# A change to a kernel

A Trainium2 kernel in raw Bass. Each change is traced through the code before it is run; then its result is given, and at the end why.

## The inputs

The reference program's inputs, by name, type and shape:

~~~text
x: float32 [128, 128, 256]
ctx_1024: float32 [128, 128, 256]
mask_1x1xSxS2_ik1: int32 [1, 1, 128, 128]
L0_attn_Wq: float32 [256, 256]
L0_attn_bq: float32 [256]
L0_attn_Wk: float32 [256, 256]
L0_attn_bk: float32 [256]
L0_attn_Wv: float32 [256, 256]
L0_attn_bv: float32 [256]
L0_attn_Wo: float32 [256, 256]
L0_attn_bo: float32 [256]
L0_xattn_wq_w: float32 [256, 256]
L0_xattn_wq_b: float32 [256]
L0_xattn_wk_w: float32 [256, 256]
L0_xattn_wk_b: float32 [256]
L0_xattn_wv_w: float32 [256, 256]
L0_xattn_wv_b: float32 [256]
L0_xattn_wo_w: float32 [256, 256]
L0_xattn_wo_b: float32 [256]
L0_ffn_W_fc: float32 [1024, 256]
L0_ffn_ln_w: float32 [1024]
L0_ffn_ln_b: float32 [1024]
L0_ffn_W_proj: float32 [256, 1024]
~~~

## The kernel

This version passes the check below. Parts that the changes do not touch are left out, as marked.

~~~python
from contextlib import ExitStack
import concourse.bass as bass
from concourse import mybir
F32, F16, BF16, I32 = mybir.dt.float32, mybir.dt.float16, mybir.dt.bfloat16, mybir.dt.int32
ALU = mybir.AluOpType
ACT = mybir.ActivationFunctionType
AX = mybir.AxisListType
P = 128
B, S, D = 128, 128, 256
H = 16
HD = D // H
F = 1024
G = 4
NG = B // G
T = G * S
KT = D // P
FT = F // P
# ... lines 18 to 20 left out
QUADS = H // 4
VW = 32
# ... lines 23 to 29 left out
HI, LO = 0, 1
# ... lines 31 to 53 left out
        self.mhalf = sb("mhalf", [P, G])
# ... lines 55 to 58 left out
        self.cntW = sb("cntW", [P, 1])
        self.mfloor = sb("mfloor", [P, 1])
def allocators(nc, stack, program):
    sb = lambda name, shape, dt=F32: stack.enter_context(nc.sbuf_tensor(name, shape, dt))
    ps = lambda name, shape, dt=F32: stack.enter_context(nc.psum_tensor(name, shape, dt))
    sem = lambda name: program.enter_context(nc.semaphore(name))
    return sb, ps, sem
def wait(engine, sem, count):
    if not isinstance(count, int) or count > 0:
        engine.wait_ge(sem, count)
def decoder_layer_kernel(nc, ins, out):
    x2_dram = nc.dram_tensor("x2_scratch", (B, S, D), F32, kind="Internal").ap()
    with ExitStack() as stack:
        sb, _, _ = allocators(nc, stack, stack)
        sh = Shared(sb)
# ... lines 74 to 76 left out
def setup(nc, program, ins, sh):
    WT, wfcT, wpT, bcol, boB, lnwB, c2B = sh.WT, sh.wfcT, sh.wpT, sh.bcol, sh.boB, sh.lnwB, sh.c2B
    ident, ident16, identb, mhalf = sh.ident, sh.ident16, sh.identb, sh.mhalf
    maskB4, maskBT4, maskcT, cntW, mfloor = sh.maskB4, sh.maskBT4, sh.maskcT, sh.cntW, sh.mfloor
    with ExitStack() as stack:
        sb, ps, sem = allocators(nc, stack, program)
# ... lines 83 to 97 left out
        bank = ps("setup_bank", [P, 8, 512])
# ... lines 99 to 108 left out
        with nc.Block() as block:
# ... lines 110 to 119 left out
            def _(act):
# ... lines 121 to 131 left out
                for n in range(8):
                    act.wait_ge(w_T, n + 1)
                    nc.scalar.activation(WT[:, n, HI], bank[:, n, :].rearrange("p (k o) -> p k o", k=KT),
                                         ACT.Copy, scale=WS).then_inc(w_hi, 1)
            @block.gpsimd
            def _(pool):
# ... lines 138 to 140 left out
                nc.gpsimd.memset(mhalf[:, :], -0.5).then_inc(zeroed, 1)
                nc.gpsimd.memset(sh.eps[:, :], LN_EPS).then_inc(zeroed, 1)
# ... lines 143 to 146 left out
            @block.vector
            def _(dve):
                dve.wait_ge(total_done, 1)
                nc.vector.tensor_scalar(thr[:, :], bank[:, 7, 0:2], 1.0 / (F * D), GAMMA_EPS, ALU.mult, ALU.add).then_inc(gamma_done, 1)
                dve.wait_ge(gamma_done, 1)
                nc.vector.tensor_scalar(nthr[:, :], thr[:, :], -0.5, None, ALU.mult).then_inc(thr_done, 1)
                dve.wait_ge(thr_done, 1)
                nc.vector.tensor_scalar(thr[:, :], thr[:, :], 0.5, None, ALU.mult).then_inc(thr_done, 1)
# ... lines 155 to 157 left out
                for n in range(2):
                    dve.wait_ge(neg_done, n + 1)
                    nc.vector.scalar_tensor_tensor(fnat[:, n], fnat[:, n], thr[:, n:n + 1], neg[:, n],
                                                   ALU.is_gt, ALU.subtract).then_inc(tern_done, 1)
                for n in range(8):
                    dve.wait_ge(w_hi, n + 1)
                    nc.vector.scalar_tensor_tensor(WT[:, n, LO].rearrange("p k o -> p (k o)"), bank[:, n, :], WS,
                                                   WT[:, n, HI].rearrange("p k o -> p (k o)"),
                                                   ALU.mult, ALU.subtract).then_inc(w_lo, 1)
                dve.wait_ge(small_in, 16 * NSMALL)
                nc.vector.tensor_scalar(bcol[:, :, :], bcol[:, :, :], WS, None, ALU.mult).then_inc(scaled, 1)
                for c in range(2 * KT):
                    last = nc.vector.tensor_copy(bvB[:, HI, c], bv_col[:, c:c + 1].broadcast_to([P, P]))
                last.then_inc(bv_split, 1)
                dve.wait_ge(bv_split, 1)
                for c in range(2 * KT):
                    last = nc.vector.tensor_tensor(bvB[:, LO, c], bv_col[:, c:c + 1].broadcast_to([P, P]), bvB[:, HI, c], ALU.subtract)
# ... lines 175 to 178 left out
                for kt in range(KT):
                    dve.wait_ge(f_T, kt + 1)
                    nc.vector.tensor_copy(wfcT[:, kt].rearrange("p (a h) -> p a h", a=2), bank[:, 2 * kt:2 * kt + 2, :]).then_inc(f_out, 1)
                dve.wait_ge(f_T, KT + 1)
                nc.vector.tensor_copy(wpT[:, :, :].rearrange("p (a t) d -> p a (t d)", a=4), bank[:, 4:8, :]).then_inc(f_out, 1)
                nc.vector.tensor_copy(wpT32[:, :, :].rearrange("p (a t) d -> p a (t d)", a=4), bank[:, 4:8, :]).then_inc(f_out, 1)
                dve.wait_ge(c2_mm, 1)
                nc.vector.tensor_copy(c2B[:, :], bank[:, 0, 0:D]).then_inc(c2_done, 1)
                dve.wait_ge(bo_mm, 1)
                nc.vector.scalar_tensor_tensor(boB[:, :, :].rearrange("p n d -> p (n d)"), bank[:, 2, :], 1.0 / WS,
                                               boB[:, :, :].rearrange("p n d -> p (n d)"), ALU.mult, ALU.add).then_inc(bo_done, 1)
# ... lines 190 to 194 left out
                nc.vector.tensor_reduce(cntW[:, :], maskc[:, :], AX.X, ALU.add).then_inc(cnt_done, 1)
                for n in range(4):
                    nc.vector.tensor_scalar(maskB4[:, n], maskc[:, :], NEG, None, ALU.mult)
                dve.wait_ge(cnt_done, 1)
                nc.vector.tensor_scalar(mfloor[:, :], cntW[:, :], 0.0, NEG, ALU.is_le, ALU.mult).then_inc(cnt_done, 1)
                dve.wait_ge(cnt_done, 2)
                nc.vector.tensor_scalar(mfloor[:, :], mfloor[:, :], MASKED * HD ** 0.5 * SHIFT, None, ALU.add).then_inc(cnt_done, 1)
                nc.vector.tensor_scalar(cntW[:, :], cntW[:, :], WS, None, ALU.mult).then_inc(cnt_done, 1)
                dve.wait_ge(m_T, 1)
                nc.vector.tensor_copy(maskcT[:, :], bank[:, 1, 0:S]).then_inc(m_out, 1)
                for n in range(G):
                    nc.vector.tensor_scalar(maskBT4[:, n], bank[:, 1, 0:S], NEG, None, ALU.mult).then_inc(m_out, 1)
            @block.tensor
            def _(pe):
                pe.wait_ge(consts, 3)
                pe.wait_ge(abs_done, 2)
                nc.tensor.matmul(bank[:, 7, 0:2], ones[:, :], asum[:, :], start=True, stop=True).then_inc(total_done, 1)
                pe.wait_ge(gamma_done, 1)
                pe.wait_ge(w_in, 16 * 8)
                for n in range(8):
                    for mt in range(KT):
                        for kt in range(KT):
                            last = nc.tensor.transpose(bank[:, n, kt * D + mt * P:kt * D + (mt + 1) * P],
# ... lines 218 to 223 left out
                for kt in range(KT):
                    for t in range(FT):
                        last = nc.tensor.transpose(bank[:, 2 * kt + t // 4, (t % 4) * P:(t % 4 + 1) * P],
                                                   fc[:, t, kt * P:(kt + 1) * P], ident[:, :])
                    last.then_inc(f_T, 1)
                for t in range(FT):
                    for m in range(KT):
                        o = (t % 2) * D + m * P
                        last = nc.tensor.transpose(bank[:, 4 + t // 2, o:o + P], pj[:, m, t * P:(t + 1) * P], ident[:, :])
# ... lines 233 to 235 left out
                for t in range(FT):
                    last = nc.tensor.matmul(bank[:, 0, 0:D], lnbB[:, t], wpT32[:, t], start=(t == 0), stop=(t == FT - 1))
                last.then_inc(c2_mm, 1)
                pe.wait_ge(bv_split, 2)
                for n, wo in enumerate((SO, XO)):
                    for m, (a, wp) in enumerate(SPLITS):
                        for kt in range(KT):
                            last = nc.tensor.matmul(bank[:, 2, n * D:(n + 1) * D], bvB[:, a, n * KT + kt], WT[:, wo, wp, kt],
                                                    start=(m == 0 and kt == 0), stop=(m == 2 and kt == KT - 1))
                last.then_inc(bo_mm, 1)
                pe.wait_ge(mc_done, 1)
                nc.tensor.transpose(bank[:, 1, 0:S], maskc[:, :], ident[:, :]).then_inc(m_T, 1)
class Chain:
    def __init__(self, name, sb, ps, sem, first_weight):
        n = name
# ... lines 251 to 257 stand in the diff
        self.ve = sb(n + "_ve", [P, G])
        self.rstd = sb(n + "_rstd", [P, G])
        self.xn = sb(n + "_xn", [P, G, D])
        self.xb = sb(n + "_xb", [P, G, D])
        self.xhl = sb(n + "_xhl", [P, 2, KT, T], F16)
        self.qk = sb(n + "_qk", [P, 4, KT, T], F16)
        self.stk = sb(n + "_stk", [P, 2, FT // 2, KT, T], F16)
        self.vals = sb(n + "_vals", [P, G, H, VW])
        self.prob = sb(n + "_prob", [P, 2, 4, T])
        self.oT = self.qk[:, :, :, :].rearrange("p a k t -> p (a k t)").bitcast(F32).rearrange("p (q t) -> p q t", q=QUADS)
        self.mx = sb(n + "_mx", [P, G * H])
        self.negm = sb(n + "_negm", [P, G * H], F16)
        self.negmT = sb(n + "_negmT", [H, T], F16)
        self.rec = sb(n + "_rec", [P, QUADS, G * 4])
        self.att = sb(n + "_att", [P, G, D])
        self.ahl = sb(n + "_ahl", [P, 2, KT, T], F16)
        self.bk = ps(n + "_bk", [P, 4, 512])
# ... lines 275 to 278 left out
        self.var_ready = sem(n + "_var_ready")
        self.rstd_ready = sem(n + "_rstd_ready")
        self.xn_ready = sem(n + "_xn_ready")
        self.xb_ready = sem(n + "_xb_ready")
        self.xT_ready = sem(n + "_xT_ready")
        self.xhi_ready = sem(n + "_xhi_ready")
        self.xlo_ready = sem(n + "_xlo_ready")
        self.qk_mm = sem(n + "_qk_mm")
        self.qk_hi = sem(n + "_qk_hi")
        self.qk_lo = sem(n + "_qk_lo")
        self.v_mm = sem(n + "_v_mm")
        self.v_ready = sem(n + "_v_ready")
# ... lines 291 to 300 left out
        self.o_out = sem(n + "_o_out")
        self.oT_ready = sem(n + "_oT_ready")
        if self.cross:
            self.den_ready = sem("cross_den_ready")
        self.rec_ready = sem(n + "_rec_ready")
        self.ao_ready = sem(n + "_ao_ready")
        self.aT_ready = sem(n + "_aT_ready")
        self.ahi_ready = sem(n + "_ahi_ready")
        self.alo_ready = sem(n + "_alo_ready")
        self.op_mm = sem(n + "_op_mm")
        self.op_out = sem(n + "_op_out")
        self.y_ready = sem(n + "_y_ready")
def attention(nc, program, ins, sh, x2_dram):
    x_groups = ins.x.rearrange("(n b) s d -> n s b d", b=G)
    ctx_groups = ins.ctx.rearrange("(n b) s d -> n s b d", b=G)
    x2_groups = x2_dram.rearrange("(n b) s d -> n s b d", b=G)
    with ExitStack() as stack:
        sb, ps, sem = allocators(nc, stack, program)
        slf = Chain("self", sb, ps, sem, 0)
        crs = Chain("cross", sb, ps, sem, 4)
        cin = sb("ctx_in", [P, G, D])
# ... lines 322 to 331 stand in the diff
        c_loaded, cT_ready, chi_ready, clo_ready = sem("c_loaded"), sem("cT_ready"), sem("chi_ready"), sem("clo_ready")
        earg_ready, ew_ready, ecnt_ready = sem("earg_ready"), sem("ew_ready"), sem("ecnt_ready")
        u_mm, ue_ready, stored = sem("u_mm"), sem("ue_ready"), sem("stored")
        def present(g):
            return g if not isinstance(g, int) or 0 <= g < NG else None
        def step(slot, i):
            slot(crs, slf, present(i - 1), present(i), present(i + 1), present(i))
            slot(slf, crs, present(i + 1), present(i - 1), present(i), present(i + 2))
        def steps(engine, slot):
            for i in range(-2, 2):
                step(slot, i)
            with engine.Fori(2, NG - 2) as i:
                step(slot, i)
            for i in range(NG - 2, NG + 1):
                step(slot, i)
        def out_bank(ch, qd):
            return ch.bk[:, 2, :] if qd == QUADS - 1 else (slf if ch.cross else crs).bk[:, 2 + qd % 2, :]
# ... lines 349 to 356 stand in the diff
                sp.dma_start(ch.stk[to:to + HD, :, j // 2], ch.qk[rows, parts]).then_inc(ch.stacked, 16)
        def sp_slot(sp, y, x, att, tail, proj, norm):
            if proj is not None and present(proj + 1) is not None:
                if x.cross:
                    ctx_group = ctx_groups[proj + 1]
                    sp.wait_ge(cT_ready, proj + 1)
                    sp.dma_start(cin[:, :, :], ctx_group).then_inc(c_loaded, 16)
                else:
                    x_group = x_groups[proj + 1]
# ... lines 366 to 378 stand in the diff
                    wait(pool, stored, 16 * tail)
                else:
                    wait(pool, crs.xb_ready, tail)
                pool.wait_ge(x.op_out, tail + 1)
                y_out = yout if x.cross else crs.src
                nc.gpsimd.tensor_tensor(y_out[:, :, :], x.att[:, :, :], x.xb[:, :, :], ALU.add).then_inc(x.y_ready, 1)
            if proj is not None:
                pool.wait_ge(x.xn_ready, proj + 1)
# ... lines 387 to 428 stand in the diff
                    act.activation(ew[:, :, :].rearrange("p b h -> p (b h)"), earg[:, :], ACT.Exp, scale=HD ** -0.5).then_inc(ew_ready, 1)
                act.wait_ge(y.mT_ready, att + 1)
                wait(act, y.m_in, 32 * att)
                act.activation(y.negmT[:, :], y.bk[0:H, 0, 0:T // 2].bitcast(F16), ACT.Copy).then_inc(y.mT_out, 1)
                act.wait_ge(y.mT_out, att + 1)
                for r in range(2):
# ... lines 435 to 449 stand in the diff
                    if n % 4 == 0 and qd > 1:
                        act.wait_ge(y.pv_done, 4 * att + qd - 1)
                    act.wait_ge(y.st_mm, 16 * att + n + 1)
                    act.activation(y.prob[:, qd % 2, n % 4], y.bk[:, n % 4, :], ACT.Exp, scale=EXP_SCALE).then_inc(y.exp_done, 1)
# ... lines 454 to 463 stand in the diff
            dve.wait_ge(ch.s_mm, 8 * g + m + 1)
            o = 2 * (m % 2)
            dve.tensor_reduce(ch.mx[:, 8 * m:8 * m + 8].rearrange("p (j r) -> p r j", r=2),
# ... lines 467 to 488 stand in the diff
                              ALU.mult).then_inc(ch.ao_ready, 1)
        def dve_slot(y, x, att, tail, proj, norm):
            dve = nc.vector
            def maxima(*eights):
                if att is not None:
# ... lines 494 to 525 stand in the diff
                    dve.tensor_scalar(y.negm[:, :], y.mx[:, :], sh.mfloor[:, :], -1.0 / SHIFT, ALU.max, ALU.mult).then_inc(y.negm_ready, 1)
                    dve.wait_ge(y.negm_ready, att + 1)
# ... lines 528 to 540 stand in the diff
            if norm is not None:
                if y.cross:
                    dve.wait_ge(slf.y_ready, norm + 1)
                else:
                    dve.wait_ge(slf.loaded, 16 * norm + 16)
                for b in range(G):
                    dve.bn_stats(y.stats[:, b], y.src[:, b]).then_inc(y.stats_done, 1)
                dve.wait_ge(y.stats_done, 4 * norm + 4)
                dve.memset(held[:, :], 0.0)
                for b in range(G):
                    last = dve.bn_aggr(y.mv[:, b], y.stats[:, b])
                last.then_inc(y.moments, 1)
                dve.wait_ge(y.moments, norm + 1)
                dve.tensor_scalar(y.ve[:, :], y.mv[:, :, 1], LN_EPS, None, ALU.add).then_inc(y.var_ready, 1)
            if norm is not None:
                dve.wait_ge(y.rstd_ready, norm + 1)
                for b in range(G):
                    last = dve.tensor_scalar(y.xn[:, b], y.src[:, b], y.mv[:, b, 0:1], y.rstd[:, b:b + 1],
                                             ALU.subtract, ALU.mult)
                last.then_inc(y.xn_ready, 1)
            if att is not None:
                for qd in range(QUADS - 1):
                    dve.wait_ge(y.pv_done, 4 * att + qd + 1)
                    dve.tensor_copy(y.oT[:, qd], out_bank(y, qd)).then_inc(y.o_out, 1)
                    if qd:
                        dve_normalise(dve, y, att, qd - 1)
                dve_normalise(dve, y, att, QUADS - 2)
        def tile_product(ch, bank, w, tile, moving):
            for n, (a, wp) in enumerate(SPLITS):
                for kt in range(KT):
                    last = nc.tensor.matmul(ch.bk[:, bank, :], sh.WT[:, w, wp, kt, tile * P:(tile + 1) * P], moving[:, a, kt, :],
                                            start=(n == 0 and kt == 0), stop=(n == 2 and kt == KT - 1))
            return last
        def token_product(ch, bank, w, b, tokens):
            for n, (a, wp) in enumerate(SPLITS):
                for kt in range(KT):
                    last = nc.tensor.matmul(ch.bk[:, bank, (b % 2) * D:(b % 2 + 1) * D], tokens[:, a, kt, b * S:(b + 1) * S],
                                            sh.WT[:, w, wp, kt, :], start=(n == 0 and kt == 0), stop=(n == 2 and kt == KT - 1))
            return last
        def turn(ch, bank, src):
            for kt in range(KT):
                for b in range(G):
                    last = nc.tensor.transpose(ch.bk[:, bank + kt, b * S:(b + 1) * S], src[:, b, kt * P:(kt + 1) * P], sh.ident[:, :])
            return last
        def pe_scores(pe, ch, g, m):
            b, eight = divmod(m, 2)
            if m == 0:
                pe.wait_ge(ch.stacked, 16 * STACK_DMAS * (g + 1))
                pe.wait_ge(ch.v_ready, 2 * g + 2)
            if m > 1:
                pe.wait_ge(ch.max_done, 8 * g + m - 1)
            if ch.cross:
                for r in range(2):
                    pe.matmul(ch.bk[:, 2 * (m % 2) + r, :], sh.identb[:, :], sh.maskB4[:, :, :], start=True, stop=False, skip_group_check=True)
            for j in range(4):
                for r in range(2):
                    rows = slice(HALF * r, HALF * r + STACK)
                    last = pe.matmul(ch.bk[:, 2 * (m % 2) + r, j * S:(j + 1) * S], ch.stk[rows, 0, j, eight, b * S:(b + 1) * S],
                                     ch.stk[rows, 1, j, eight, b * S:(b + 1) * S], start=not ch.cross, stop=True, skip_group_check=True)
            last.then_inc(ch.s_mm, 1)
        def pe_shifted(pe, ch, g, n):
            if n == 0:
# ... lines 603 to 607 left out
            if ch.cross:
                pe.matmul(ch.bk[:, n % 4, :], sh.identb[:, :], sh.maskBT4[:, :, :], start=True, stop=False, skip_group_check=True)
            rows = slice(HALF * (n % 2), HALF * (n % 2 + 1))
            for b in range(G):
                last = pe.matmul(ch.bk[:, n % 4, b * S:(b + 1) * S], ch.stk[rows, 1, n // 2 % 4, n // 8, b * S:(b + 1) * S],
                                 ch.stk[rows, 0, n // 2 % 4, n // 8, b * S:(b + 1) * S], start=not ch.cross, stop=True, skip_group_check=True)
            last.then_inc(ch.st_mm, 1)
        def pe_values(pe, ch, g, qd):
            pe.wait_ge(ch.exp_done, 16 * g + 4 * qd + 4)
            if qd == 2:
                pe.wait_ge(ch.o_out, 4 * g + 1)
            for b in range(G):
                for jq in range(4):
                    last = pe.matmul(out_bank(ch, qd)[32 * jq:32 * jq + VW, b * S:(b + 1) * S], ch.vals[:, b, 4 * qd + jq, :],
                                     ch.prob[:, qd % 2, jq, b * S:(b + 1) * S], start=True, stop=True, skip_group_check=True)
            last.then_inc(ch.pv_done, 1)
        def pe_turn_outputs(pe, ch, g, qd):
            pe.wait_ge(ch.o_out, 4 * g + qd + 1)
            for b in range(G):
                last = pe.transpose(turned_bank(ch, qd)[:, b * S:(b + 1) * S], ch.oT[:, qd, b * S:(b + 1) * S], sh.ident[:, :])
            last.then_inc(ch.oT_ready, 1)
        def pe_slot(y, x, att, tail, proj, norm):
            pe = nc.tensor
            other = chl if x.cross else x.xhl
            def scores(*eights):
                if att is not None:
                    for m in eights:
# ... lines 635 to 689 stand in the diff
            if att is not None:
                pe.wait_ge(y.negm_ready, att + 1)
                for b in range(G):
# ... lines 693 to 700 stand in the diff
                    pe.wait_ge(x.op_out, tail + 1)
                tiles(2, 3)
            if att is not None and y.cross:
                for b in range(G):
                    last = pe.matmul(y.bk[:, 2 + b // 2, (b % 2) * D:(b % 2 + 1) * D], sh.maskcT[:, :],
# ... lines 706 to 717 stand in the diff
                        pe_shifted(pe, y, att, n)
                    if qd == 1:
                        if proj is not None:
                            pe.wait_ge(x.qk_lo, 4 * proj + 4)
                            pe.wait_ge(x.v_ready, 2 * proj + 2)
                        if tail is not None:
                            pe.wait_ge(x.op_out, tail + 1)
                    if qd > 0:
                        pe_values(pe, y, att, qd - 1)
                    if qd > 1:
                        pe_turn_outputs(pe, y, att, qd - 2)
                pe_turn_outputs(pe, y, att, QUADS - 2)
                pe_values(pe, y, att, QUADS - 1)
                pe.wait_ge(y.ao_ready, 4 * att + 2)
        with nc.Block() as block:
            @block.sync
            def _(sp):
                sp.dma_start(slf.src[:, :, :], x_groups[0]).then_inc(slf.loaded, 16)
                sp.dma_start(cin[:, :, :], ctx_groups[0]).then_inc(c_loaded, 16)
# ... lines 737 to 739 left out
            @block.gpsimd
            def _(pool):
                for ch in (slf, crs):
                    nc.gpsimd.memset(ch.vals[:, :, :, :], 0.0).then_inc(primed, 1)
# ... lines 744 to 750 left out
                for ch in (slf, crs):
                    nc.gpsimd.memset(ch.vals[:, :, :, HD:HD + 1], WS).then_inc(primed, 1)
                steps(pool, lambda *a: pool_slot(pool, *a))
            @block.scalar
# ... lines 755 to 757 left out
            @block.vector
            def _(dve):
                steps(dve, dve_slot)
            @block.tensor
            def _(pe):
                steps(pe, pe_slot)
def ffn(nc, program, sh, x2_dram, out):
# ... lines 765 to 768 left out
    with ExitStack() as stack:
        sb, ps, sem = allocators(nc, stack, program)
        src = sb("ffn_src", [P, 2, G, D])
        stats = sb("ffn_stats", [P, G, 6])
        mv = sb("ffn_mv", [P, G, 2])
        ve = sb("ffn_ve", [P, G])
        rstd = sb("ffn_rstd", [P, G])
        nmr = sb("ffn_nmr", [P, G])
        xn = sb("ffn_xn", [P, G, D])
        xc = sb("ffn_xc", [P, 2, G, D])
        xhl = sb("ffn_xhl", [P, 2, 2, KT, 2 * S], F16)
# ... lines 780 to 785 left out
        chl = sb("chl", [P, 2, 2, FT, S], F16)
        yn = sb("yn", [P, 2, D])
        y = sb("ffn_y", [P, 2, G, D])
# ... lines 789 to 796 left out
        moments, var_ready, rstd_ready = sem("ffn_moments"), sem("ffn_var_ready"), sem("ffn_rstd_ready")
        nmr_ready, xn_ready, xc_ready = sem("ffn_nmr_ready"), sem("ffn_xn_ready"), sem("ffn_xc_ready")
        xT_ready, xhi_ready, xlo_ready = sem("ffn_xT_ready"), sem("ffn_xhi_ready"), sem("ffn_xlo_ready")
        h_mm, hid_ready, hstats_done, hmv_ready = sem("h_mm"), sem("hid_ready"), sem("hstats_done"), sem("hmv_ready")
        hve_ready, hrstd_ready = sem("hve_ready"), sem("hrstd_ready")
        cen_ready, cenT_ready, chi_ready, clo_ready = sem("cen_ready"), sem("cenT_ready"), sem("cenhi_ready"), sem("cenlo_ready")
# ... lines 803 to 823 left out
        def pool_body(i):
            pool = nc.gpsimd
            for u in range(BODY):
                k, c = BODY * i + u, u % G
                half, n = 1 - u // G, 2 * i + u // G + 1
                if c == 0 and here(4 * n):
                    pool.wait_ge(moments, n + 1)
                    pool.tensor_tensor(ve[:, :], mv[:, :, 1], sh.eps[:, :], ALU.add).then_inc(var_ready, 1)
                    pool.wait_ge(var_ready, n + 1)
                    wait(pool, xn_ready, 2 * n)
                    pool.tensor_tensor(rstd[:, :], ve[:, :], sh.mhalf[:, :], ALU.pow).then_inc(rstd_ready, 1)
                if c == 0 and here(k):
                    pool.wait_ge(xn_ready, 2 * n)
                    wait(pool, y_ready, 4 * n - 8)
                    pool.tensor_tensor(xc[:, 1 - half], src[:, 1 - half], sh.c2B[:, :].unsqueeze(1).broadcast_to([P, G, D]),
                                       ALU.add).then_inc(xc_ready, 1)
                if here(k - 1):
                    v = (u - 1) % BODY
                    pool.wait_ge(hmv_ready, k)
                    pool.tensor_tensor(hve[:, v:v + 1], hmv[:, v, 1:2], sh.eps[:, 0:1], ALU.add).then_inc(hve_ready, 1)
                    pool.wait_ge(hve_ready, k)
                    pool.tensor_tensor(hrstd[:, v:v + 1], hve[:, v:v + 1], sh.mhalf[:, 0:1], ALU.pow).then_inc(hrstd_ready, 1)
                if here(k - 2):
                    h, b = (u - 2) % BODY // G, (u - 2) % G
                    if b == 0:
                        m = 2 * i + (u - 2) // G
                        pool.wait_ge(xc_ready, m + 1)
                        wait(pool, stored[h], 16 * (i + (u - 2) // BODY))
                    pool.wait_ge(yn_ready, k - 1)
                    pool.tensor_tensor(y[:, h, b], yn[:, u % 2], xc[:, h, b], ALU.add).then_inc(y_ready, 1)
        def act_body(i):
            act = nc.scalar
            for u in range(BODY):
# ... lines 857 to 861 left out
                if here(k - 1):
                    act.wait_ge(cenT_ready, k)
                    act.activation(chl[:, (u - 1) % 2, HI].rearrange("p (a t) s -> p a (t s)", a=2), cbk[:, :, :], ACT.Copy).then_inc(chi_ready, 1)
                if u % 2 == 0 and here(k + 2):
                    act.wait_ge(xT_ready, pair + 2)
                    act.activation(xhl[:, (u // 2 + 1) % 2, HI], xbk[:, :, :], ACT.Copy).then_inc(xhi_ready, 1)
                if here(k - 2):
# ... lines 869 to 871 left out
                    wait(act, y_ready, k - 3)
                    act.activation(yn[:, u % 2], ybk[:, 0:D], ACT.Copy, scale=hrstd[:, v:v + 1]).then_inc(yn_ready, 1)
                if c % 2 and here(4 * n):
# ... lines 875 to 878 left out
                    last.then_inc(xn_ready, 1)
        def dve_body(i):
            dve = nc.vector
            for u in range(BODY):
# ... lines 883 to 890 left out
                if c == 1 and here(4 * n):
                    dve.wait_ge(rstd_ready, n + 1)
                    dve.scalar_tensor_tensor(nmr[:, :], mv[:, :, 0], -1.0, rstd[:, :], ALU.mult, ALU.mult).then_inc(nmr_ready, 1)
                if here(k):
# ... lines 895 to 902 left out
                    dve.scalar_tensor_tensor(cen[:, u % 2], hid[:, u % 2], hmv[:, u, 0:1], sh.lnwB[:, :],
                                             ALU.subtract, ALU.mult).then_inc(cen_ready, 1)
                if here(k - 1):
                    dve.wait_ge(chi_ready, k)
                    dve.tensor_tensor(chl[:, (u - 1) % 2, LO].rearrange("p (a t) s -> p a (t s)", a=2), cbk[:, :, :],
                                      chl[:, (u - 1) % 2, HI].rearrange("p (a t) s -> p a (t s)", a=2), ALU.subtract).then_inc(clo_ready, 1)
                if u % 2 == 0 and here(k + 2):
                    dve.wait_ge(xhi_ready, pair + 2)
                    r = (u // 2 + 1) % 2
                    dve.tensor_tensor(xhl[:, r, LO], xbk[:, :, :], xhl[:, r, HI], ALU.subtract).then_inc(xlo_ready, 1)
# ... lines 913 to 917 left out
        def pe_body(i):
            pe = nc.tensor
            for u in range(BODY):
                k, pair = BODY * i + u, BODY // 2 * i + u // 2
                if here(k):
                    if u % 2 == 0:
                        pe.wait_ge(xlo_ready, pair + 1)
# ... lines 925 to 931 left out
                if here(k - 1):
                    pe.wait_ge(cen_ready, k)
                    wait(pe, clo_ready, k - 1)
# ... lines 935 to 937 left out
                if u % 2 == 0 and here(k + 2):
                    pe.wait_ge(xn_ready, pair + 2)
# ... lines 940 to 943 left out
                    last.then_inc(xT_ready, 1)
                if here(k - 2):
                    pe.wait_ge(clo_ready, k - 1)
                    wait(pe, yn_ready, k - 2)
# ... lines 948 to 990 left out
~~~

## The check

Each version is built for the chip and then run in the instruction-level simulator with its race detector on. The run must end, and the outputs must be finite and agree with the reference within bounds. A version can fail by a data race, a semaphore race, a deadlock, NaN or inf, wrong values, a read of memory that it has not written, or a refusal by the build. The simulator fills memory that was never written with NaN and refuses most reads of bytes that still belong to an earlier tile. The race detector takes semaphore waits and drains, with what follows from them, as order. Queue order serves between TensorE's matmuls and transposes, except in the row-tile case below; on another engine it does not order a compute instruction's write after an earlier compute instruction's read, whatever the distance. It also counts as data races, when nothing orders them, two engines on one PSUM bank and 32-partition quadrant, reads included; two matmuls from different row tiles of one tiling mode into one bank and quadrant; and two Pool instructions in which different Q7 cores both read or both write the same 16 partitions, the cores being counted from each operand's start partition. A wait on an engine's compute instruction covers its earlier compute instructions. Most reads of SBUF or PSUM bytes last written under another tensor's name are refused, padding included.

## Change 1, to the kernel above

~~~diff
--- before.py
+++ after.py
@@ -251,7 +251,8 @@
         self.cross = name == "cross"
         self.wq, self.wk, self.wv, self.wo = range(first_weight, first_weight + 4)
         self.which = 1 if self.cross else 0
-        self.order = (2, 3, 0, 1) if self.cross else (0, 1, 2, 3)
+        self.qv = 2 if self.cross else 0
+        self.ko = 0 if self.cross else 2
         self.src = sb(n + "_src", [P, G, D])
         self.stats = sb(n + "_stats", [P, G, 6])
         self.mv = sb(n + "_mv", [P, G, 2])
@@ -322,10 +323,8 @@
         chl = sb("ctx_hl", [P, 2, KT, T], F16)
         earg = sb("earg", [P, G * H])
         ew = sb("ew", [P, G, H])
-        ecnt = sb("ecnt", [P, G, H])
-        ue = sb("ue", [P, G, D])
-        nsum = sb("nsum", [P, QUADS, G, 4 * HD])
-        dsum = sb("dsum", [P, QUADS, G * 4])
+        ue = sb("ue", [P, G, H, HD + 1])
+        total = sb("total", [P, QUADS, G, 4, HD + 1])
         yout = sb("yout", [P, G, D])
         held = sb("held_wait", [P, 1])
         primed = sem("primed")
@@ -349,8 +348,7 @@
         def turned_bank(ch, qd):
             return ch.bk[:, 1, :] if qd == QUADS - 1 else (slf if ch.cross else crs).bk[:, (0, 1, 3)[qd], :]
         def stack_rows(sp, ch, g, block):
-            parts, done, count = ((slice(1, 3), ch.qk_hi, 4), (slice(0, 3, 2), ch.qk_lo, 4 if ch.cross else 2),
-                                  (slice(1, 4, 2), ch.qk_lo, 2 if ch.cross else 4))[block]
+            parts, done, count = ((slice(1, 3), ch.qk_hi, 4), (slice(0, 3, 2), ch.qk_lo, 2), (slice(1, 4, 2), ch.qk_lo, 4))[block]
             sp.wait_ge(done, 4 * g + count)
             for j in range(FT):
                 rows, to = slice(HD * j, HD * j + HD), HALF * (j % 2) + HD * block
@@ -366,13 +364,20 @@
                     sp.wait_ge(slf.xb_ready, proj + 1)
                     sp.dma_start(slf.src[:, :, :], x_group).then_inc(slf.loaded, 16)
             if proj is not None:
-                for block in (0, 2, 1) if x.cross else (0, 1, 2):
+                for block in range(3):
                     stack_rows(sp, x, proj, block)
             if x.cross and tail is not None:
                 x2_group = x2_groups[tail]
                 sp.wait_ge(crs.y_ready, tail + 1)
                 sp.dma_start(x2_group, yout[:, :, :]).then_inc(stored, 16)
         def pool_slot(pool, y, x, att, tail, proj, norm):
+            def deviations():
+                if norm is not None:
+                    pool.wait_ge(y.var_ready, norm + 1)
+                    wait(pool, y.xn_ready, norm)
+                    nc.gpsimd.tensor_tensor(y.rstd[:, :], y.ve[:, :], sh.mhalf[:, :], ALU.pow).then_inc(y.rstd_ready, 1)
+            if x.cross:
+                deviations()
             if tail is not None:
                 pool.wait_ge(x.xb_ready, tail + 1)
                 if x.cross:
@@ -387,42 +392,46 @@
                 wait(pool, x.y_ready, proj)
                 nc.gpsimd.tensor_tensor(x.xb[:, :, :], x.src[:, :, :], sh.boB[:, x.which:x.which + 1, :].broadcast_to([P, G, D]),
                                         ALU.add).then_inc(x.xb_ready, 1)
-            if norm is not None:
-                pool.wait_ge(y.var_ready, norm + 1)
-                wait(pool, y.xn_ready, norm)
-                nc.gpsimd.tensor_tensor(y.rstd[:, :], y.ve[:, :], sh.mhalf[:, :], ALU.pow).then_inc(y.rstd_ready, 1)
-        def act_qk(act, ch, g, turn):
-            n = ch.order[turn]
-            act.wait_ge(ch.qk_mm, 4 * g + turn + 1)
-            if turn == 0:
+            if not x.cross:
+                deviations()
+        def qk_bank(ch, n):
+            return ch.bk[:, (ch.ko if n > 1 else ch.qv) + n % 2, :]
+        def act_qk(act, ch, g, n):
+            act.wait_ge(ch.qk_mm, 4 * g + n + 1)
+            if n == 0:
                 wait(act, ch.stacked, 16 * STACK_DMAS * g)
-            act.activation(ch.qk[:, 1 + n // 2, n % 2], ch.bk[:, n, :], ACT.Identity,
+            act.activation(ch.qk[:, 1 + n // 2, n % 2], qk_bank(ch, n), ACT.Identity,
                            bias=sh.bcol[:, 2 * ch.which + n // 2, n % 2:n % 2 + 1]).then_inc(ch.qk_hi, 1)
         def act_slot(y, x, att, tail, proj, norm):
             act = nc.scalar
+            def hi(turned, hl, bank, hi_ready, g):
+                if g is not None:
+                    act.wait_ge(turned, g + 1)
+                    act.activation(hl[:, HI], x.bk[:, bank:bank + 2, :], ACT.Copy).then_inc(hi_ready, 1)
+            def tiles(*some):
+                if proj is not None:
+                    for n in some:
+                        act_qk(act, x, proj, n)
+            def values_out():
+                if proj is not None:
+                    for n in range(2):
+                        act.wait_ge(x.v_mm, 2 * proj + n + 1)
+                        act.activation(x.vals[:, 2 * n:2 * n + 2, :, 0:HD].rearrange("p b h d -> p (b h) d"),
+                                       x.bk[:, x.qv + n, :].rearrange("p (a d) -> p a d", d=HD), ACT.Copy).then_inc(x.v_ready, 1)
             def products_out():
                 if tail is not None:
                     act.wait_ge(x.op_mm, tail + 1)
-                    act.activation(x.att[:, :, :].rearrange("p b d -> p (b d)"), x.bk[:, 2:4, :].rearrange("p a d -> p (a d)"),
+                    act.activation(x.att[:, :, :].rearrange("p b d -> p (b d)"), x.bk[:, x.ko:x.ko + 2, :].rearrange("p a d -> p (a d)"),
                                    ACT.Copy, scale=1.0 / WS).then_inc(x.op_out, 1)
-            if proj is not None and x.cross:
-                act.wait_ge(cT_ready, proj + 1)
-                act.activation(chl[:, HI], x.bk[:, 2:4, :], ACT.Copy).then_inc(chi_ready, 1)
-            if tail is not None:
-                act.wait_ge(x.aT_ready, tail + 1)
-                act.activation(x.ahl[:, HI], x.bk[:, 0:2, :], ACT.Copy).then_inc(x.ahi_ready, 1)
-            if proj is not None:
-                if x.cross:
-                    act_qk(act, x, proj, 0)
-                act.wait_ge(x.xT_ready, proj + 1)
-                act.activation(x.xhl[:, HI], x.bk[:, 0:2, :], ACT.Copy).then_inc(x.xhi_ready, 1)
-                if x.cross:
-                    act_qk(act, x, proj, 1)
-            if not x.cross:
+            if x.cross:
+                hi(x.xT_ready, x.xhl, x.qv, x.xhi_ready, proj)
+                hi(cT_ready, chl, x.ko, chi_ready, proj)
+                tiles(0, 1, 2, 3)
+            else:
+                hi(x.aT_ready, x.ahl, 0, x.ahi_ready, tail)
+                hi(x.xT_ready, x.xhl, x.qv, x.xhi_ready, proj)
                 products_out()
-            if proj is not None:
-                for turn in (2, 3) if x.cross else (0, 1):
-                    act_qk(act, x, proj, turn)
+                tiles(0, 1)
             if att is not None:
                 if y.cross:
                     act.wait_ge(earg_ready, att + 1)
@@ -435,15 +444,12 @@
                     act.dma_start(y.stk[HALF * r + STACK:HALF * (r + 1), 0].rearrange("p a k t -> p (a k) t"),
                                   y.negmT[:, :].unsqueeze(1).broadcast_to([H, PAIRS, T])).then_inc(y.m_in, 16)
             if x.cross:
+                hi(x.aT_ready, x.ahl, 0, x.ahi_ready, tail)
+                values_out()
                 products_out()
-            if proj is not None:
-                if not x.cross:
-                    for turn in (2, 3):
-                        act_qk(act, x, proj, turn)
-                for n in range(2):
-                    act.wait_ge(x.v_mm, 2 * proj + n + 1)
-                    act.activation(x.vals[:, 2 * n:2 * n + 2, :, 0:HD].rearrange("p b h d -> p (b h) d"),
-                                   x.bk[:, n, :].rearrange("p (a d) -> p a d", d=HD), ACT.Copy).then_inc(x.v_ready, 1)
+            else:
+                tiles(2, 3)
+                values_out()
             if att is not None:
                 for n in range(H):
                     qd = n // 4
@@ -454,10 +460,9 @@
                 act.wait_ge(y.pv_done, 4 * att + QUADS)
                 act.wait_ge(y.o_out, 4 * att + QUADS - 1)
                 act.activation(y.oT[:, QUADS - 1], out_bank(y, QUADS - 1), ACT.Copy).then_inc(y.o_out, 1)
-        def dve_qk(dve, ch, g, turn):
-            n = ch.order[turn]
-            dve.wait_ge(ch.qk_hi, 4 * g + turn + 1)
-            dve.scalar_tensor_tensor(ch.qk[:, 3 * (n // 2), n % 2], ch.bk[:, n, :],
+        def dve_qk(dve, ch, g, n):
+            dve.wait_ge(ch.qk_hi, 4 * g + n + 1)
+            dve.scalar_tensor_tensor(ch.qk[:, 3 * (n // 2), n % 2], qk_bank(ch, n),
                                      sh.bcol[:, 2 * ch.which + n // 2, n % 2:n % 2 + 1],
                                      ch.qk[:, 1 + n // 2, n % 2], ALU.add, ALU.subtract).then_inc(ch.qk_lo, 1)
         def dve_max(dve, ch, g, m):
@@ -467,22 +472,18 @@
                               ch.bk[:, o:o + 2, :].rearrange("p r (j k) -> p r j k", j=4), AX.X, ALU.max).then_inc(ch.max_done, 1)
         def dve_normalise(dve, ch, g, qd):
             dve.wait_ge(ch.oT_ready, 4 * g + qd + 1)
-            bank = turned_bank(ch, qd)
-            o = bank.rearrange("p (b h c) -> p b h c", b=G, h=4)
-            num, den = o[:, :, :, 0:HD], bank[:, HD::VW]
+            o = turned_bank(ch, qd).rearrange("p (b h c) -> p b h c", b=G, h=4)[:, :, :, 0:HD + 1]
             if qd == 0:
                 wait(dve, ch.y_ready, g)
             if ch.cross:
                 if qd == 0:
                     dve.wait_ge(ue_ready, 2 * g + 2)
                     dve.wait_ge(ecnt_ready, g + 1)
-                summed = nsum[:, qd].rearrange("p b (h d) -> p b h d", d=HD)
-                dve.tensor_tensor(summed, num, ue[:, :, qd * 4 * HD:(qd + 1) * 4 * HD].rearrange("p b (h d) -> p b h d", d=HD), ALU.add)
-                dve.tensor_tensor(dsum[:, qd].rearrange("p (b h) -> p b h", b=G), o[:, :, :, HD],
-                                  ecnt[:, :, 4 * qd:4 * qd + 4], ALU.add).then_inc(ch.den_ready, 1)
+                dve.tensor_tensor(total[:, qd], o, ue[:, :, 4 * qd:4 * qd + 4, :], ALU.add).then_inc(ch.den_ready, 1)
                 dve.wait_ge(ch.den_ready, 4 * g + qd + 1)
-                num, den = summed, dsum[:, qd]
-            dve.reciprocal(ch.rec[:, qd], den).then_inc(ch.rec_ready, 1)
+                o = total[:, qd]
+            num, den = o[:, :, :, 0:HD], o[:, :, :, HD]
+            dve.reciprocal(ch.rec[:, qd].rearrange("p (b h) -> p b h", b=G), den).then_inc(ch.rec_ready, 1)
             dve.wait_ge(ch.rec_ready, 4 * g + qd + 1)
             dve.tensor_tensor(ch.att[:, :, qd * 4 * HD:(qd + 1) * 4 * HD].rearrange("p b (h d) -> p b h d", d=HD), num,
                               ch.rec[:, qd].rearrange("p (b h) -> p b h", b=G).unsqueeze(3).broadcast_to([P, G, 4, HD]),
@@ -494,32 +495,32 @@
                     for m in eights:
                         dve_max(dve, y, att, m)
             def lo(hi_ready, hl, bank, lo_ready, g):
-                dve.wait_ge(hi_ready, g + 1)
-                dve.tensor_tensor(hl[:, LO], x.bk[:, bank:bank + 2, :], hl[:, HI], ALU.subtract).then_inc(lo_ready, 1)
-            def tiles(*turns):
+                if g is not None:
+                    dve.wait_ge(hi_ready, g + 1)
+                    dve.tensor_tensor(hl[:, LO], x.bk[:, bank:bank + 2, :], hl[:, HI], ALU.subtract).then_inc(lo_ready, 1)
+            def tiles(*some):
                 if proj is not None:
-                    for turn in turns:
-                        dve_qk(dve, x, proj, turn)
+                    for n in some:
+                        dve_qk(dve, x, proj, n)
             maxima(0)
             if tail is not None:
                 dve_normalise(dve, x, tail, QUADS - 1)
-            if proj is not None and x.cross:
-                lo(chi_ready, chl, 2, clo_ready, proj)
-            maxima(1, 2)
-            if tail is not None:
+            maxima(1)
+            if x.cross:
+                lo(x.xhi_ready, x.xhl, x.qv, x.xlo_ready, proj)
+                maxima(2)
+                lo(chi_ready, chl, x.ko, clo_ready, proj)
+                maxima(3)
+                tiles(0)
+                maxima(4)
+                tiles(1)
+                maxima(5, 6, 7)
+            else:
+                maxima(2)
                 lo(x.ahi_ready, x.ahl, 0, x.alo_ready, tail)
-            maxima(3)
-            if x.cross:
-                tiles(0)
-            maxima(4)
-            if proj is not None:
-                lo(x.xhi_ready, x.xhl, 0, x.xlo_ready, proj)
-            if x.cross:
-                tiles(1)
-            maxima(5)
-            if x.cross:
-                tiles(2)
-            maxima(6, 7)
+                maxima(3, 4)
+                lo(x.xhi_ready, x.xhl, x.qv, x.xlo_ready, proj)
+                maxima(5, 6, 7)
             if att is not None:
                 dve.wait_ge(y.max_done, 8 * att + 8)
                 if y.cross:
@@ -528,13 +529,17 @@
                     dve.tensor_scalar(earg[:, :], y.negm[:, :], 0.0, MASKED * HD ** 0.5, ALU.min, ALU.add).then_inc(earg_ready, 1)
                 else:
                     dve.tensor_scalar(y.negm[:, :], y.mx[:, :], -1.0 / SHIFT, None, ALU.mult).then_inc(y.negm_ready, 1)
-            tiles(*((3,) if x.cross else (0, 1, 2, 3)))
+            if x.cross:
+                tiles(2, 3)
+                lo(x.ahi_ready, x.ahl, 0, x.alo_ready, tail)
+            else:
+                tiles(0, 1, 2, 3)
             if att is not None and y.cross:
                 dve.wait_ge(ew_ready, att + 1)
-                dve.tensor_scalar(ecnt[:, :, :], ew[:, :, :], sh.cntW[:, :], None, ALU.mult).then_inc(ecnt_ready, 1)
+                dve.tensor_scalar(ue[:, :, :, HD], ew[:, :, :], sh.cntW[:, :], None, ALU.mult).then_inc(ecnt_ready, 1)
                 for n in range(2):
                     dve.wait_ge(u_mm, 2 * att + n + 1)
-                    dve.tensor_tensor(ue[:, 2 * n:2 * n + 2].rearrange("p b (h d) -> p (b h) d", d=HD),
+                    dve.tensor_tensor(ue[:, 2 * n:2 * n + 2, :, 0:HD].rearrange("p b h d -> p (b h) d"),
                                       y.bk[:, 2 + n, :].rearrange("p (a d) -> p a d", d=HD),
                                       ew[:, 2 * n:2 * n + 2].rearrange("p b h -> p (b h)").unsqueeze(2).broadcast_to([P, 2 * H, HD]),
                                       ALU.mult).then_inc(ue_ready, 1)
@@ -635,55 +640,69 @@
                         if m == 1 and tail is not None:
                             pe.wait_ge(x.ao_ready, 4 * tail + 3)
                         pe_scores(pe, y, att, m)
-            def tiles(*turns):
+            def tiles(*some):
                 if proj is not None:
-                    for turn in turns:
-                        n = x.order[turn]
-                        tile_product(x, n, (x.wq, x.wk)[n // 2], n % 2, other if n > 1 else x.xhl).then_inc(x.qk_mm, 1)
+                    for n in some:
+                        tile_product(x, (x.ko if n > 1 else x.qv) + n % 2, (x.wq, x.wk)[n // 2], n % 2,
+                                     other if n > 1 else x.xhl).then_inc(x.qk_mm, 1)
+            def values():
+                if proj is not None:
+                    for n in range(2):
+                        pe.wait_ge(x.qk_lo, 4 * proj + n + 1)
+                        for b in (2 * n, 2 * n + 1):
+                            last = token_product(x, x.qv + n, x.wv, b, other)
+                        last.then_inc(x.v_mm, 1)
             def products(*batches):
                 if tail is not None:
                     for b in batches:
-                        last = token_product(x, 2 + b // 2, x.wo, b, x.ahl)
+                        last = token_product(x, x.ko + b // 2, x.wo, b, x.ahl)
                         if b == G - 1:
                             last.then_inc(x.op_mm, 1)
+            def turn_input():
+                pe.wait_ge(x.xn_ready, proj + 1)
+                turn(x, x.qv, x.xn).then_inc(x.xT_ready, 1)
             scores(0, 1)
-            if proj is not None and x.cross:
-                pe.wait_ge(c_loaded, 16 * proj + 16)
-                if tail is not None:
-                    pe.wait_ge(x.o_out, 4 * tail + 4)
-                turn(x, 2, cin).then_inc(cT_ready, 1)
             if tail is not None:
                 pe_turn_outputs(pe, x, tail, QUADS - 1)
-            scores(2)
-            if tail is not None:
-                pe.wait_ge(x.ao_ready, 4 * tail + 4)
-                turn(x, 0, x.att).then_inc(x.aT_ready, 1)
-            scores(3)
-            if proj is not None and x.cross:
-                pe.wait_ge(clo_ready, proj + 1)
+            if x.cross:
+                if proj is not None:
+                    turn_input()
+                scores(2)
+                if proj is not None:
+                    pe.wait_ge(c_loaded, 16 * proj + 16)
+                    if tail is not None:
+                        pe.wait_ge(x.ao_ready, 4 * tail + 4)
+                    turn(x, x.ko, cin).then_inc(cT_ready, 1)
+                scores(3)
+                if proj is not None:
+                    pe.wait_ge(x.xlo_ready, proj + 1)
                 tiles(0)
-            scores(4)
-            if proj is not None:
-                pe.wait_ge(x.xn_ready, proj + 1)
-                if tail is not None:
-                    pe.wait_ge(x.alo_ready, tail + 1)
-                turn(x, 0, x.xn).then_inc(x.xT_ready, 1)
-            if x.cross:
+                scores(4)
                 tiles(1)
-            scores(5)
-            if tail is not None:
-                pe.wait_ge(x.alo_ready, tail + 1)
-            if not x.cross:
-                products(0, 1)
-                scores(6)
-                products(2, 3)
-            if proj is not None:
-                pe.wait_ge(x.xlo_ready, proj + 1)
-            if x.cross:
+                scores(5)
+                if proj is not None:
+                    pe.wait_ge(clo_ready, proj + 1)
                 tiles(2)
                 scores(6, 7)
                 tiles(3)
             else:
+                scores(2)
+                if tail is not None:
+                    pe.wait_ge(x.ao_ready, 4 * tail + 4)
+                    turn(x, 0, x.att).then_inc(x.aT_ready, 1)
+                scores(3, 4)
+                if proj is not None:
+                    if tail is not None:
+                        pe.wait_ge(x.alo_ready, tail + 1)
+                    turn_input()
+                scores(5)
+                if tail is not None:
+                    pe.wait_ge(x.alo_ready, tail + 1)
+                products(0, 1)
+                scores(6)
+                products(2, 3)
+                if proj is not None:
+                    pe.wait_ge(x.xlo_ready, proj + 1)
                 tiles(0)
                 scores(7)
                 tiles(1)
@@ -693,8 +712,14 @@
                     last = pe.transpose(y.bk[0:H, 0, b * S // 2:(b + 1) * S // 2].bitcast(F16), y.negm[:, b * H:(b + 1) * H], sh.ident16[:, :])
                 last.then_inc(y.mT_ready, 1)
             if x.cross:
-                if proj is not None:
-                    pe.wait_ge(x.qk_lo, 4 * proj + 2)
+                if tail is not None:
+                    pe.wait_ge(x.ao_ready, 4 * tail + 4)
+                    if proj is not None:
+                        pe.wait_ge(x.qk_lo, 4 * proj + 4)
+                    turn(x, 0, x.att).then_inc(x.aT_ready, 1)
+                values()
+                if tail is not None:
+                    pe.wait_ge(x.alo_ready, tail + 1)
                 products(0, 1, 2, 3)
             else:
                 if tail is not None:
@@ -706,12 +731,8 @@
                                      y.vals[:, b, :, 0:HD], start=True, stop=True)
                     if b % 2:
                         last.then_inc(u_mm, 1)
-            if proj is not None:
-                for n in range(2):
-                    pe.wait_ge(x.qk_lo, 4 * proj + x.order.index(n) + 1)
-                    for b in (2 * n, 2 * n + 1):
-                        last = token_product(x, n, x.wv, b, other)
-                    last.then_inc(x.v_mm, 1)
+            if not x.cross:
+                values()
             if att is not None:
                 for qd in range(QUADS):
                     for n in range(4 * qd, 4 * qd + 4):
~~~

### Trace

**Step 1. The hunks, in order.**
- Chain: `order` goes. `qv`/`ko` are 0/2 for self and 2/0 for cross.
- Buffers: `ecnt`, `nsum`, `dsum` go. `ue` becomes [P,G,H,17] and `total` [P,4,4,4,17] arrives.
- `stack_rows`: one table of `qk_lo` counts (2, then 4). The SP block order becomes 0,1,2.
- Pool: the `rstd` pow becomes `deviations()`, first in cross slots and last in self slots.
- ACT: `qk_bank`, `hi`, `tiles`, `values_out`. `products_out` reads `ko:ko+2`. In cross slots the order is xT, cT, tiles, aT, values, products.
- DVE: one add per quad into `total`. The `lo` calls are reordered and counts go to `ue[..., HD]`.
- PE: cross input turns into banks 2,3 and context into 0,1. The att turn moves behind the maxima transposes, then values (2,3), then products (0,1).

**Step 2. Space and shapes.** Old bytes: 256 + 4096 + 4096 + 256 = 8704. New bytes: 4·16·17·4 = 4352, twice, which is 8704. No growth. `ue[:, 2n:2n+2, :, 0:HD]` merges (b h), since the b stride of 272 is 16·17. The `total` add has one PSUM input and one SBUF input on DVE, which is legal.

**Step 3. Are all 17 columns of `ue` written before the add?** Columns 0:16 come from the two `ue_ready` writes and column 16 from the `ecnt_ready` write. The add at qd 0 follows `ue_ready, 2*g+2` and `ecnt_ready, g+1`. Rewriting `ue` for the next group follows `den_ready, 4*g+4` from the last quad. `total` is rewritten only after `wait(dve, ch.y_ready, g)`, which lies behind Pool, `op_out`, the PE products and the att turn's `ao_ready` wait, so the last reads of `total` are over.

**Step 4. Stack counts.** Tiles now run n = 0,1 (Q) and 2,3 (K) in both chains. Block 0 waits for `qk_hi` 4g+4. Block 1 takes parts 0 and 2: Q lo needs `qk_lo` 4g+2, and K hi is already covered. Block 2 takes parts 1 and 3 and waits for 4g+4. The counts match the new order.

**Step 5. Cross slot, middle trip i=5** (y=slf att 6; x=crs tail 4, proj 5; norm 7). PE turns oT[3] into bank 1 after `o_out` 20, so ACT's read of bank 2 is over before `turn_input` writes banks 2,3. The context turn into 0,1 waits for `ao_ready` 20, which closes DVE's read of bank 1. Tile 0 into bank 2 waits for `xlo_ready` 6, and tile 2 into bank 0 waits for `clo_ready` 6. The att turn into 0,1 waits for `qk_lo` 24, so the K reads are over. Values into bank 2+n wait for `qk_lo` 20+n+1. Products into 0,1 wait for `alo_ready` 5. Every PE write inside this slot has its wait.

**Step 6. Does the interleaving deadlock?** DVE runs max 0, normalise, max 1, xlo, max 2, clo, max 3. PE gives scores 0,1, the oT turn, the xn turn, scores 2, the cin turn, scores 3. Scores 2 needs `max_done` +1 and scores 3 needs +2, both earlier on DVE than the `lo` that needs the turn. DVE's `lo(x.ahi_ready...)` needs ACT past `mT_ready`, and PE issues those transposes before the att turn; `negm` is ahead of it on DVE. Pool's early `deviations()` needs `var_ready`. DVE's path to it needs `slf.loaded` 16·7+16, which SP issues after `slf.xb_ready` from the preceding self slot. No cycle appears.

**Step 7. Aliased oT and qk.** Quad q of oT is `qk[:, q]`. Tile 2's lo goes to `qk[:, 3]`, over oT[3]. Its `qk_hi` wait descends from `qk_mm`, issued by PE after the turn that read oT[3]. Ordered.

**Step 8. Who frees crs banks 0,1 for the next cross scores?** Formerly banks 0,1 held V, and ACT copied the products (2,3) before V. `pe.wait_ge(ch.v_ready, 2 * g + 2)` in `pe_scores` therefore covered both reads. Now the products sit in 0,1 and ACT runs `values_out()` and then `products_out()`, so `v_ready` comes before the read of banks 0,1. In the middle trips self att 6 runs in the same slot, and at qd 1 PE does `pe.wait_ge(x.op_out, tail + 1)`. That closes the question for i ≤ NG-2, where att = i+1 exists.

**Step 9. The last trips, NG = 32.** In the cross slot at i=31, att = present(32) = None, tail = 30, proj = 31. PE issues the att turn, the values, the `alo_ready` 31 wait and the products into crs banks 0,1, with `op_mm` reaching 31. The block with the `op_out` wait is under `if att is not None` and is skipped. ACT then waits for `op_mm` 31 and reads `x.bk[:, 0:2, :]`.

Next is i=32, first slot: y=crs, att = 31, x=slf, tail = present(32) = None, proj None. PE goes straight to `scores(0, 1)`. At m=0 it waits for `stacked` 16·STACK_DMAS·32 and `v_ready` 64, then the mask matmul with `start=True` writes `ch.bk[:, 0, :]` and bank 1.

**Step 10. Does either wait imply that ACT's read is over?** `v_ready` 64 is posted by the second `values_out` activation, which ACT issues before `products_out`. A wait on a compute instruction covers that engine's earlier compute instructions, not later ones. `stacked` descends from `qk_hi` 128 and `qk_lo` 128, earlier still. The last SP store ahead of group 31's stack DMAs waits for an older tail's `y_ready`. The `ao_ready` wait at m=1 needs tail, which is None. No path leads from `op_out` 31 to this PE write. ACT's read of crs banks 0,1 and PE's write of them are unordered: an overwrite hazard, and two engines on one bank and quadrant. The Trainium skill's PSUM page says such concurrent access is not arbitrated and raises a collision error.

**Step 11. The other end, i=0.** Cross tail None, proj 0. The earlier slf turned banks in crs are covered by `ao_ready` 4 before slf's att turn in the first slot. The slot's own qd 1 waits cover `qk_lo` and `v_ready`. This end is ordered.

**Step 12. Weighing.** Arithmetic, space and the semaphore counts hold. One fault was found, on the drain trip, and no schedule supplies the missing order. The forecast is that the race detector reports a data race on cross PSUM bank 0 or 1, between the last steady product copy on ACT (tail 30) and the score matmuls of group 31.

Verdict before the run: it fails with a data race (chance of passing: 6 in 100).

### Result

The version failed with a data race.

~~~text
PsumBankConflict: PSUM bank conflict (core 0): PE WRITE(cross_bk) and the earlier Activation READ(cross_bk) both use PSUM bank 4, partitions 0-31, and nothing orders them: the earlier instruction is Activation instruction #1913 and engine PE is only synchronized with Activation instructions through #1912.
Prior Instruction I-1502 : ACT Activation wait:S[cross_op_mm]>=31 out=[dt.float32@cross_att_set:[[1024, 128], [1, 1024]]] in=[dt.float32@cross_bk_set:[[2048, 128], [1, 1024]], 0, 0.125, 0] func=ActivationFunctionType.Copy  update:S[cross_op_out]++1
Current Instruction I-5963 :  PE Matmult wait:S[cross_v_ready]>=64 out=[dt.float32@cross_bk_set:[[2048, 128], [1, 512]]] in=[dt.bfloat16@maskB4_set:[[512, 128], [1, 512]], dt.bfloat16@identb_set:[[128, 128], [1, 128]]] start_tensor_calc=True stop_tensor_calc=False tile_size=(128, 128) tile_position=(0, 0) 
~~~

## Trying a fix

Steps 9 and 10 already found this fault. ACT instruction #1913 is the `cross_op_mm` >= 31 copy, while PE's mask matmul, waiting for `cross_v_ready` >= 64, is synchronized only through #1912. A wait on `op_out` in `pe_scores` supplies the missing order on every trip.

~~~diff
--- before.py
+++ after.py
@@ -593,4 +593,5 @@
                 pe.wait_ge(ch.stacked, 16 * STACK_DMAS * (g + 1))
                 pe.wait_ge(ch.v_ready, 2 * g + 2)
+                wait(pe, ch.op_out, g)
             if m > 1:
                 pe.wait_ge(ch.max_done, 8 * g + m - 1)
~~~

Before scores of group g, each chain has copied out the products of tails 0 to g-1, so `op_out` stands at g: 31 for the failing trip, and 0, which `wait` skips, for the first. The copy needs only earlier PE work, so no cycle arises, and the next increment follows later PE products. For self the wait is redundant. The remaining risk is a second fault in the reordered drain trips, or one resting on left-out lines. Chance of passing: 88 in 100.

The patched version passed the check.

The run confirms that `wait(pe, ch.op_out, g)` clears the reported race and that no further fault stops the check; the patched version was not run on a chip. It cures the fault by waiting for the read itself. No overlap and no part of the change is given up: in the middle trips PE has already waited for that count at qd 1, and for self `v_ready` covers it. The printed code shows no other place to mend.

## Why change 1 failed

The rule is the one stated with the check: a wait on an engine's compute instruction covers its earlier compute instructions, not its later ones. In the starting kernel ACT copied the cross products from banks 2 and 3 before it copied V, so the `v_ready` wait in `pe_scores` covered both reads.

The Trainium skill's PSUM page gives the harm: colliding reads return wrong data. PE could also overwrite products not yet copied. A chip could be harmed by this race, but the failing version was not run on one.

The trace in hindsight. The forecast was right, and for the reported cause. Steps 8 to 10 decided it, and they hold. Recounted, NG = 128/4 = 32, tail 30 gives `op_mm` 31, and proj 31 gives `v_ready` 64. The space sum is 8704 bytes on both sides. The failing run confirms the missing order of step 10. The patched version then passed, so in the simulator no deadlock or further race showed in the lines that steps 6 and 7 trace.

To carry over. When a change swaps which PSUM banks hold which result, or the order of the copies out of them, check that the waits ahead of the bank's next write cover the last read, by a count that comes from that read or from something ordered after it, also on the drain trips where slot arguments are None and conditional waits vanish.
